# A change to a kernel

A Trainium2 kernel in raw Bass. Each change is traced through the code before it is run; then its result is given, and at the end why.

## The inputs

The reference program's inputs, by name, type and shape:

~~~text
L0_attn_x: float32 [4, 512, 256]
L0_attn_pre_norm_w: float32 [256]
L0_attn_w_a: float32 [256, 256]
L0_attn_w_i: float32 [256, 256]
L0_attn_w_v: float32 [256, 256]
L0_attn_out_proj_w: float32 [256, 256]
L0_attn_decay_bias: float32 [256]
L0_attn_ffn_norm_w: float32 [256]
L0_attn_w_gate_up: float32 [256, 2048]
L0_attn_w_down: float32 [1024, 256]
L0_ffn_w_router: float32 [256, 8]
L0_ffn_w_fc: float32 [8, 256, 256]
L0_ffn_w_proj: float32 [8, 256, 256]
~~~

## The kernel

This version passes the check below. Parts that the changes do not touch are left out, as marked.

~~~python
import concourse.bass as bass
from concourse import mybir
from contextlib import ExitStack
ALU = mybir.AluOpType
ACT = mybir.ActivationFunctionType
F32 = mybir.dt.float32
F32R = mybir.dt.float32r
F16 = mybir.dt.float16
BF16 = mybir.dt.bfloat16
I32 = mybir.dt.int32
U32 = mybir.dt.uint32
AX = mybir.AxisListType
P = 128
SCAN = 64
LN_EPS = 1e-5
RMS_EPS = 1e-6
DECAY_MIN = 1e-10
GAIN_MIN = 1e-4
LOW = -3.0e38
KB = 1024
class Chain:
    def __init__(self, eng, sem):
        self.eng, self.sem, self.n = eng, sem, 0
    def step(self, ins):
        ins.then_inc(self.sem, 1)
        self.n += 1
        self.eng.wait_ge(self.sem, self.n)
def recurrent_moe_block(nc, x, pre_norm_w, w_a, w_i, w_v, out_proj_w, decay_bias, ffn_norm_w,
                        w_gate_up, w_down, w_router, w_fc, w_proj, out):
    B, S, D = x.shape
    E = w_router.shape[1]
    FF = w_down.shape[0]
    K = D // P
    J = S // P
    T = B * J
    M = FF // P
    TOP = 2
    XG = 4
    YB = 4
    N = T * P
    ROW = D + E
    NB = (TOP * T * P - E) // P + E
# ... lines 43 to 45 left out
    xh_dram = nc.dram_tensor("xh_dram", [N + P, ROW], F32, kind="Internal").ap()
    xh_t = xh_dram[0:N, 0:D].rearrange("(b j p) d -> b p j d", p=P, j=J)
    acc_dram = [nc.dram_tensor(f"acc{u}_dram", [N + P, D], F32, kind="Internal").ap() for u in range(2)]
    acc_t = [a[0:N].rearrange("(b j p) d -> b p j d", p=P, j=J) for a in acc_dram]
    with ExitStack() as ctx:
        def sem(name):
            return ctx.enter_context(nc.semaphore(name))
        ROOM = 212000
        arena = ctx.enter_context(nc.sbuf_tensor("arena", [P, ROOM // 4], F32))
        ORIGIN = nc.sbuf_base - ROOM
        top = [0]
        def room(size):
            at = top[0]
            top[0] = (at + size + 31) // 32 * 32
            assert top[0] <= ROOM, top[0]
            return at
        SIZE = {F32: 4, F32R: 4, F16: 2, BF16: 2, I32: 4, U32: 4}
        def put(name, shape, dt=F32, at=None):
            size = SIZE[dt]
            for n in shape[1:]:
                size *= n
            at = room(size) if at is None else at
            return nc.alloc_sbuf_tensor_at(name, shape, dt, offset=ORIGIN + at)
        pre_w, ffn_w, bias = put("pre_w", [P, K]), put("ffn_w", [P, K]), put("bias", [P, K])
        ident, ones = put("ident", [P, P]), put("ones", [P, P])
        before, ones_bf = put("before", [P, P], BF16), put("ones_bf", [P, P], BF16)
# ... lines 72 to 90 left out
        def halves(name, shape, hi, lo):
            return put(name + "_hi", shape, F32R, hi), put(name + "_lo", shape, F32R, lo), put(name + "_raw", shape, F32, lo)
# ... lines 93 to 100 left out
        Wo = put("Wo", [P, K, D])
        hT = [(put(f"hT{u}_hi", [P, K, S], F32R, at), put(f"hT{u}_lo", [P, K, S], F32R, at + 4 * KB))
              for u, at in enumerate((Wpj_hi_at, Wpj_hi_at + 8 * KB))]
        slot_at = [room(8 * KB) for _ in range(3)]
        dec = [put(f"dec{b}", [P, K, S], F32, slot_at[b % 3]) for b in range(B)]
        gi = [put(f"gi{b}", [P, K, S], F32, slot_at[b % 3] + 4 * KB) for b in range(B)]
        cum_at = room(4 * KB)
        cum = put("cum", [P, K, S], F32, cum_at)
        X = [put(f"X{b}", [P, J, D]) for b in range(B)]
        h2T_at = [room(8 * KB), slot_at[1]]
        h2T = [(put(f"h2T{u}_hi", [P, K, S], F32R, at), put(f"h2T{u}_lo", [P, K, S], F32R, at + 4 * KB))
               for u, at in enumerate(h2T_at)]
        gu_at = room(4 * KB)
        gu = [put(f"gu{u}", [P, S], F32, gu_at + 2 * KB * u) for u in range(2)]
        guT_at = room(8 * KB)
        gain = [put(f"gain{b}", [P, K, S], F32, at) for b, at in enumerate((cum_at, gu_at, cum_at, guT_at))]
        guT = [(put(f"guT{u}_hi", [P, S], F32R, guT_at + 4 * KB * u),
                put(f"guT{u}_lo", [P, S], F32R, guT_at + 4 * KB * u + 2 * KB)) for u in range(2)]
        xhT = [put(f"xhT{u}", [P, K, S], F32, guT_at + 4 * KB * u) for u in range(2)]
        moe_at = room(20 * KB - 256)
        at_lane = put("at_lane", [P, TOP * T, P], F16, moe_at)
        zero = put("zero", [P, ROW], F32, moe_at)
        id_block = put("id_block", [P, TOP * T, NB + 1], F16, moe_at + 8 * KB)
        h2_first = put("h2_first", [P, J, D], F32, moe_at + 8 * KB + 2560)
        junk_first = put("junk_first", [P, J, D], BF16, moe_at + 8 * KB + 2560)
        over = [moe_at + 12 * KB + 2560]
        def small(name, shape, dt=F32):
            size = SIZE[dt]
            for n in shape[1:]:
                size *= n
            at = over[0]
            over[0] = (at + size + 31) // 32 * 32
            return put(name, shape, dt, at)
        logit, lg2, tmp = small("logit", [P, T, E]), small("lg2", [P, T, E]), small("tmp", [P, T, E])
        best, first = small("best", [P, TOP, T]), small("first", [P, TOP, T])
# ... lines 136 to 151 left out
        over = [moe_at]
        xg = [small(f"xg{u}", [P, ROW]) for u in range(XG)]
        xgT = [(small(f"xgT{u}_hi", [P, K, P], F32R), small(f"xgT{u}_lo", [P, K, P], F32R)) for u in range(2)]
        act_e = [small(f"act_e{u}", [P, D]) for u in range(2)]
        aT = [(small(f"aT{u}_hi", [P, K, P], F32R), small(f"aT{u}_lo", [P, K, P], F32R)) for u in range(2)]
        yb = [small(f"yb{u}", [P, D]) for u in range(YB)]
        assert over[0] <= moe_at + 20 * KB - 256
        h2 = [h2_first] + [put("h2", [P, J, D], F32, cum_at)] * (B - 1)
        junk = [junk_first] + [put("junk", [P, J, D], BF16, cum_at)] * (B - 1)
        ps = ctx.enter_context(nc.psum_tensor("ps", [P, 8, 512], F32))
        x_loaded = [sem(f"x_loaded{b}") for b in range(B)]
# ... lines 163 to 167 left out
        xh_stored = [sem(f"xh_stored{b}") for b in range(B)]
        xT_done, hT_hi, hT_split, xhT_copied = sem("xT_done"), sem("hT_hi"), sem("hT_split"), sem("xhT_copied")
        logit_done, logit_copied = sem("logit_done"), sem("logit_copied")
        q2_ready, q_ready = sem("q2_ready"), sem("q_ready")
        zero_row, zero_stored = sem("zero_row"), sem("zero_stored")
        x_copied = sem("x_copied")
        aiv_done, a_ready, ig_ready, iv_ready = sem("aiv_done"), sem("a_ready"), sem("ig_ready"), sem("iv_ready")
        square_ready, sqrt_ready, signal_ready, rec_ready = (sem("square_ready"), sem("sqrt_ready"),
                                                             sem("signal_ready"), sem("rec_ready"))
        o_done, x1_done, ssq_ready, rn2_ready = sem("o_done"), sem("x1_done"), sem("ssq_ready"), sem("rn2_ready")
        h2_ready, h2T_done, h2T_hi, h2T_split = sem("h2_ready"), sem("h2T_done"), sem("h2T_hi"), sem("h2T_split")
        gap_ready, prob_ready, w_tok_ready, w_tok_stored = (sem("gap_ready"), sem("prob_ready"), sem("w_tok_ready"),
                                                            sem("w_tok_stored"))
        both_ready, count_done, count_taken = sem("both_ready"), sem("count_done"), sem("count_taken")
        block_ready, lane_ready = sem("block_ready"), sem("lane_ready")
        slots_done, routed, experts_ready = sem("slots_done"), sem("routed"), sem("experts_ready")
# ... lines 184 to 194 left out
        def rows(w):
            return w.rearrange("(k p) n -> p k n", p=P)
# ... lines 197 to 205 left out
        FFN_FIRST, FFN_ALL = 6, len(pieces)
# ... lines 207 to 210 left out
        ALL = len(pieces)
        UNDER_SCAN, UNDER_ROUTING = ALL - 4, ALL - 1
        w_loaded = [sem(f"w_loaded{n}") for n in range(ALL)]
        TX, LOGIT = 0, 7
        T1, T2, FC, PJ = 2, 3, 6, 7
        DOWN = 4
        def rec_bank(b, n):
            return 2 + (6 * b + n) % 5
        def rec_taken(b, n):
            return (a_ready, ig_ready, iv_ready)[n // 2], K * b + n % 2 + 1
        FIRST = 4
        LAST = 19
        PROJECT = {5: 1, 9: 2, 15: 3}
        TURN = {6: 1, 12: 2, 18: 3}
        def first_block(d):
            return sum((3 if e == LAST else 2) + (e in PROJECT) + (e in TURN) for e in range(FIRST, d))
        def blocks_of(d):
            return range(first_block(d), first_block(d) + (3 if d == LAST else 2))
        def block_after(d):
            return first_block(d) + 2
        assert blocks_of(LAST)[-1] == NB - 1
        def added(i):
            return y_added[i % 2], 16 * (i // 2 + 1)
        def gu_bank(d):
            if d < FIRST:
                return 2 * ((d + 1) % 2)
            return 0 if d <= LAST else 2 * ((d - LAST) % 2)
        def gu_bank_before(d):
            for e in range(d - 1, -1, -1):
                if gu_bank(e) == gu_bank(d):
                    return e
            return None
        def gu_is_split(d):
            return (gu_split_pool, d + 1) if d < FIRST else (gu_split, d + 1 - FIRST)
        PRODUCTS = ((0, 0), (0, 1), (1, 0))
        block = ctx.enter_context(nc.Block())
        @block.sync
        def _(sp):
            def load_x(b):
                sp.dma_start(X[b][:, :, :], x_t[b]).then_inc(x_loaded[b], 16)
            def load_piece(n):
                sp.dma_start(pieces[n][1][2], pieces[n][0]).then_inc(w_loaded[n], 16)
# ... lines 253 to 264 left out
            sp.wait_ge(zero_row, 1)
            sp.dma_start(xh_dram[N:N + P], zero[:, :]).then_inc(zero_stored, 16)
            sp.dma_start(acc_dram[0][N:N + P], zero[:, 0:D]).then_inc(zero_stored, 16)
            sp.dma_start(acc_dram[1].rearrange("(n p) d -> p n d", p=P),
                         zero[:, None, 0:D].to_broadcast([P, T + 1, D])).then_inc(zero_stored, 16)
            sp.dma_start(acc_dram[0][0:N], x.rearrange("b s d -> (b s) d")).then_inc(x_copied, 16)
            sp.wait_ge(aiv_done, 6 * B)
            for n in range(UNDER_SCAN, UNDER_ROUTING):
                load_piece(n)
            sp.wait_ge(w_tok_ready, 1)
            sp.dma_start(xh_dram[0:N, D:ROW].rearrange("(t p) e -> p t e", p=P), w_tok[:, :, :]).then_inc(w_tok_stored, 16)
            sp.wait_ge(routed, 1)
            sp.wait_ge(experts_ready, 1)
            for n in range(UNDER_ROUTING, ALL):
# ... lines 279 to 288 left out
        def _(pe):
            def product(dst, lhs, rhs, start, stop, group=False):
                return nc.tensor.matmul(dst, lhs, rhs, start=start, stop=stop, skip_group_check=group)
            def keep_clock(n, bank):
                for _ in range(n):
                    nc.tensor.matmul(ps[:, bank, 0:P], ones_bf[:, :], before[:, :], start=True, stop=True)
            def transpose_tokens(src, bank, done):
                for k in range(K):
                    for j in range(J):
                        last = nc.tensor.transpose(ps[:, bank + k, j * P:(j + 1) * P],
                                                   src[:, j, k * P:(k + 1) * P], ident[:, :])
                last.then_inc(done, 1)
            def transpose_x(c):
                pe.wait_ge(xh_ready, c + 1)
                if c:
                    pe.wait_ge(xhT_copied, c)
                transpose_tokens(X[c], TX, xT_done)
            def logits(c):
                pe.wait_ge(xhT_copied, c + 1)
                if c == 0:
                    pe.wait_ge(router_loaded, 16)
                for j in range(J):
                    t = J * c + j
                    for k in range(K):
                        last = nc.tensor.matmul(ps[:, LOGIT, t * E:(t + 1) * E], xhT[c % 2][:, k, j * P:(j + 1) * P],
                                                Wr[:, k, :], start=k == 0, stop=k == K - 1)
                last.then_inc(logit_done, 1)
            def aiv(b, n):
                what, r = n // 2, n % 2
# ... lines 318 to 345 left out
            def transpose_h2(b, k):
                if k == 0:
                    pe.wait_ge(h2_ready, b + 1)
                    if b == 0:
                        pe.wait_ge(x1_done, J)
                    else:
                        pe.wait_ge(*[(gu_ready, d + 1) for d in TURN if TURN[d] == b][0])
                for j in range(J):
                    last = nc.tensor.transpose(ps[:, k, j * P:(j + 1) * P], h2[b][:, j, k * P:(k + 1) * P], ident[:, :])
                last.then_inc(h2T_done, 1)
            def count():
                pe.wait_ge(ig_ready, K * 2 + 1)
                pe.wait_ge(both_ready, 1)
                bothv = both[:, :, :].rearrange("p e t -> p (e t)")
                nc.tensor.matmul(ps[:, 6, 0:E * T], before[:, :], bothv, start=True, stop=True)
                nc.tensor.matmul(ps[:, 7, 0:E * T], ones_bf[:, :], bothv, start=True, stop=True).then_inc(count_done, 1)
            def slots():
                pe.wait_ge(a_ready, K * B)
                for k in range(TOP):
                    pe.wait_ge(block_ready, k + 1)
                    pe.wait_ge(lane_ready, 2 * k + 2)
                    for n in range(k * T, (k + 1) * T):
                        last = nc.tensor.matmul(ps[:, 6, 0:NB + 1], at_lane[:, n, :], id_block[:, n, :],
                                                start=n == 0, stop=n == TOP * T - 1)
                last.then_inc(slots_done, 1)
            def gate_up(d, side, part=None):
                b, m = divmod(d, M)
                if side == 0 and part in (None, 0):
                    if m == 0:
                        pe.wait_ge(h2T_split, K * (b + 1))
                    if b == 0 and m in (0, 4):
                        pe.wait_ge(w_lo, FFN_FIRST if m == 0 else FFN_ALL)
                    if d == 0:
                        pe.wait_ge(ig_ready, K * B)
                    if d - 1 in PROJECT:
                        pe.wait_ge(x1_done, J * (PROJECT[d - 1] + 1))
                    if d - 1 in TURN:
                        pe.wait_ge(h2T_split, K * (TURN[d - 1] + 1))
                    if d == LAST + 1:
                        pe.wait_ge(a_split, NB)
                    if gu_bank_before(d) is not None:
                        pe.wait_ge(gu_ready, gu_bank_before(d) + 1)
                col = side * FF + m * P
                steps = [(l, h, k) for l, h in PRODUCTS for k in range(K)]
                lo, hi = (0, len(steps)) if part is None else (3 * part, 3 * part + 3)
                for n in range(lo, hi):
                    l, h, k = steps[n]
                    last = product(ps[:, gu_bank(d) + side, :], Wgu[l][:, k, col:col + P], h2T[b % 2][h][:, k, :],
                                   n == 0, n == len(steps) - 1, part is not None)
                if hi == len(steps):
                    last.then_inc(g_done if side == 0 else u_done, 1)
            def down(d, js=range(J)):
                b, m = divmod(d, M)
                if js[0] == 0:
                    pe.wait_ge(*gu_is_split(d))
                    if m == 0 and b:
                        pe.wait_ge(down_added, b)
                    if m == 0 and b == 0:
                        pe.wait_ge(iv_ready, K * B)
                for j in js:
                    for n, (l, h) in enumerate(PRODUCTS):
                        last = product(ps[:, DOWN + j // 2, (j % 2) * D:(j % 2 + 1) * D],
                                       guT[d % 2][l][:, j * P:(j + 1) * P], Wd[h][:, m, :],
                                       m == 0 and j % 2 == 0 and n == 0, m == M - 1 and n == 2, True)
                if js[-1] == J - 1:
                    last.then_inc(down_done, 1)
# ... lines 412 to 434 left out
            output_projection(0, 0)
            output_projection(0, 1)
            for n in range(2, 6):
                aiv(2, n)
            transpose_h2(0, 0)
            transpose_h2(0, 1)
            aiv(3, 0)
            count()
            for n in range(1, 6):
                aiv(3, n)
            for d in range(FIRST):
                gate_up(d, 0)
                gate_up(d, 1)
                if d:
                    down(d - 1)
                if d == 0:
                    slots()
            pe.wait_ge(experts_ready, 1)
            sets = [[pe.alloc_register(f"expert{s}_{v}") for v in range(XG)] for s in range(2)]
            expert = {}
            def load_experts(i):
                n = min(XG, NB - i)
                regs = sets[i // XG % 2][:n]
                pe.reg_load(regs, expert_u[0:1, i:i + n])
                for v, reg in enumerate(regs):
                    expert[i + v] = pe.snap(reg, min_val=0, max_val=E - 1)
            def block_transpose(bank, src, done):
                for k in range(K):
                    last = nc.tensor.transpose(ps[:, bank, k * P:(k + 1) * P], src[:, k * P:(k + 1) * P], ident[:, :])
                last.then_inc(done, 1)
            def layer(bank, lhs, w, v, done):
                for n, (l, h) in enumerate(PRODUCTS):
                    for k in range(K):
                        last = product(ps[:, bank, 0:D], lhs[l][:, k, :], w[h][:, v, k, :],
                                       n + k == 0, n == 2 and k == K - 1)
                last.then_inc(done, 1)
            def expert_in(i):
                if i < NB:
                    pe.wait_ge(xg_loaded[i % XG], 16 * (i // XG + 1))
                    if i:
                        pe.wait_ge(xg_split, i)
                    else:
                        pe.wait_ge(gu_ready, FIRST - 1)
                    block_transpose(T1, xg[i % XG], t1_done)
                if 0 <= i - 2 < NB:
                    if i == 2:
                        pe.wait_ge(we_lo, ALL - FFN_ALL)
                    pe.wait_ge(a_split, i - 1)
                    if i - 2:
                        pe.wait_ge(y_ready, i - 2)
                    else:
                        pe.wait_ge(count_taken, 1)
                    layer(PJ, aT[i % 2], Wpj, expert[i - 2], pj_done)
            def expert_out(i):
# ... lines 489 to 493 left out
                if i < NB:
# ... lines 495 to 497 left out
                    else:
                        pe.wait_ge(routed, 1)
                        pe.wait_ge(we_lo, 4)
                    layer(FC, xgT[i % 2], Wfc, expert[i], fc_done)
# ... lines 502 to 543 left out
        def _(act):
            A = nc.scalar
            def weights_hi(n):
                if n == UNDER_SCAN:
                    act.wait_ge(aiv_done, 6 * B)
                act.wait_ge(w_loaded[n], 16)
                A.activation(pieces[n][1][0], pieces[n][1][2], ACT.Copy).then_inc(w_hi, 1)
            def normalise_x(c):
                act.wait_ge(rstd_ready, c + 1)
                for j in range(J):
                    t = J * c + j
                    last = A.activation(X[c][:, j, :], X[c][:, j, :], ACT.Identity, scale=rn1[:, t:t + 1],
                                        bias=nb1[:, t:t + 1])
                last.then_inc(xh_ready, 1)
            def store_xh(c):
                act.wait_ge(xh_ready, c + 1)
                act.dma_start(xh_t[c], X[c][:, :, :]).then_inc(xh_stored[c], 16)
            def split_h(c):
                act.wait_ge(xT_done, c + 1)
                if c == 0:
                    act.wait_ge(small_loaded, 48)
                if c >= 2:
                    act.wait_ge(aiv_done, 6 * (c - 1))
                for k in range(K):
                    A.activation(hT[c % 2][0][:, k, :], ps[:, TX + k, :], ACT.Copy,
                                 scale=pre_w[:, k:k + 1]).then_inc(hT_hi, 1)
            def copy_xh(c):
                act.wait_ge(hT_split, K * (c + 1))
                if c >= 2:
                    act.wait_ge(logit_done, c - 1)
                A.activation(xhT[c % 2][:, :, :], ps[:, TX:TX + 2, :], ACT.Copy).then_inc(xhT_copied, 1)
            def decay(b, r):
                act.wait_ge(aiv_done, 6 * b + r + 1)
                if b == 3:
                    act.wait_ge(o_done, 2)
                A.activation(dec[b][:, r, :], ps[:, rec_bank(b, r), :], ACT.Sigmoid, bias=bias[:, r:r + 1]).then_inc(a_ready, 1)
                act.wait_ge(a_ready, K * b + r + 1)
                if b == 2:
                    act.wait_ge(rec_ready, r + 1)
                if b == 3:
                    act.wait_ge(logit_done, 3)
                A.activation(gain[b][:, r, :], dec[b][:, r, :], ACT.Square).then_inc(square_ready, 1)
            def input_gate(b, r):
                act.wait_ge(aiv_done, 6 * b + 3 + r)
                A.activation(gi[b][:, r, :], ps[:, rec_bank(b, 2 + r), :], ACT.Sigmoid).then_inc(ig_ready, 1)
            def gains(b):
                for r in range(K):
                    act.wait_ge(square_ready, K * b + r + 1)
                    A.activation(gain[b][:, r, :], gain[b][:, r, :], ACT.Sqrt, scale=-1.0,
                                 bias=one[:, 0:1]).then_inc(sqrt_ready, 1)
            def squares(b):
                for j in range(J):
                    act.wait_ge(x1_done, J * b + j + 1)
                    last = A.activation(junk[b][:, j, :], X[b][:, j, :], ACT.Square, accum_out=ssq[:, J * b + j:J * b + j + 1])
                last.then_inc(ssq_ready, 1)
            def normalise(b):
                act.wait_ge(rn2_ready, b + 1)
                for j in range(J):
                    last = A.activation(h2[b][:, j, :], X[b][:, j, :], ACT.Copy, scale=rn2[:, J * b + j:J * b + j + 1])
                last.then_inc(h2_ready, 1)
            def split_h2(b):
                if b >= 2:
                    act.wait_ge(u_done, M * (b - 1))
                for k in range(K):
                    act.wait_ge(h2T_done, K * b + k + 1)
                    A.activation(h2T[b % 2][0][:, k, :], ps[:, k, :], ACT.Copy,
                                 scale=ffn_w[:, k:k + 1]).then_inc(h2T_hi, 1)
            def probabilities():
                act.wait_ge(gap_ready, 1)
                for k, sign in enumerate((1.0, -1.0)):
                    A.activation(prob[:, k, :], gap[:, :], ACT.Sigmoid, scale=sign).then_inc(prob_ready, 1)
            def gate(d):
                act.wait_ge(g_done, d + 1)
                if d >= 2:
                    act.wait_ge(*gu_is_split(d - 2))
                else:
                    act.wait_ge(signal_ready, K + d + 1)
                A.activation(gu[d % 2][:, :], ps[:, gu_bank(d), :], ACT.Silu).then_inc(sg_ready, 1)
            def split_gu(d):
                act.wait_ge(gu_ready, d + 1)
                if d >= 2:
                    act.wait_ge(down_done, d - 1)
                if d < 2:
                    act.wait_ge(logit_done, B)
                    act.wait_ge(signal_ready, K * B)
                A.activation(guT[d % 2][0][:, :], gu[d % 2][:, :], ACT.Copy).then_inc(gu_hi, 1)
            flat = "p k n -> p (k n)"
            def block_in(i):
                act.wait_ge(t1_done, i + 1)
                if i >= 2:
                    act.wait_ge(fc_done, i - 1)
                A.activation(xgT[i % 2][0][:, :, :].rearrange(flat), ps[:, T1, 0:D], ACT.Copy).then_inc(xg_hi, 1)
            def block_y(i):
                act.wait_ge(pj_done, i + 1)
                act.wait_ge(p_ready, i + 1)
                if i >= YB:
                    act.wait_ge(*added(i - YB))
                A.activation(yb[i % YB][:, :], ps[:, PJ, 0:D], ACT.Copy,
                             scale=p_slot[:, i % 4:i % 4 + 1]).then_inc(y_ready, 1)
            def block_middle(i):
                act.wait_ge(t2_done, i + 1)
                if i >= 2:
                    act.wait_ge(pj_done, i - 1)
                A.activation(aT[i % 2][0][:, :, :].rearrange(flat), ps[:, T2, 0:D], ACT.Copy).then_inc(a_hi, 1)
            def block_relu(i):
                act.wait_ge(fc_done, i + 1)
                if i >= 2:
                    act.wait_ge(t2_done, i - 1)
                A.activation(act_e[i % 2][:, :], ps[:, FC, 0:D], ACT.Relu).then_inc(relu_done, 1)
# ... lines 653 to 656 left out
            for n in range(3):
                weights_hi(n)
            normalise_x(0)
            store_xh(0)
# ... lines 661 to 668 left out
            split_h(1)
            gains(0)
            copy_xh(1)
            store_xh(2)
# ... lines 673 to 680 left out
            copy_xh(3)
            weights_hi(3)
            squares(0)
            weights_hi(4)
            weights_hi(5)
            normalise(0)
            decay(2, 0)
            decay(2, 1)
            input_gate(2, 0)
            input_gate(2, 1)
            weights_hi(6)
            split_h2(0)
            decay(3, 0)
            decay(3, 1)
            probabilities()
            input_gate(3, 0)
            input_gate(3, 1)
            gains(1)
            gains(2)
            weights_hi(7)
            weights_hi(8)
            gains(3)
            for n in range(9, 13):
                weights_hi(n)
            for d in range(FIRST):
                gate(d)
                split_gu(d)
                if d < 3:
                    weights_hi(UNDER_SCAN + d)
            weights_hi(ALL - 1)
            for d in range(FIRST, B * M):
                if d <= LAST:
                    for v, i in enumerate(blocks_of(d)):
                        block_in(i)
                        if v == 0 and d > FIRST:
                            split_gu(d - 1)
                        if i >= 2:
                            block_y(i - 2)
                        if v == 0:
                            gate(d)
                        if i >= 1:
                            block_middle(i - 1)
                        block_relu(i)
                        if v == 0 and d - 1 in PROJECT:
                            squares(PROJECT[d - 1])
                        if v == 1 and d in TURN:
                            normalise(TURN[d])
                else:
                    if d == LAST + 1:
                        split_gu(d - 1)
# ... lines 731 to 744 left out
        def _(dve):
            chain = Chain(dve, dve_chain)
            V = nc.vector
            def statistics(c):
                dve.wait_ge(x_loaded[c], 16)
                for t in range(J * c, J * (c + 1)):
                    last = V.bn_stats(stats[:, t, :], X[c][:, t % J, :])
                chain.step(last)
                for t in range(J * c, J * (c + 1)):
                    last = V.bn_aggr(mv[:, t, :], stats[:, t, :])
                chain.step(last)
                V.tensor_scalar(negm[:, J * c:J * (c + 1)], mv[:, J * c:J * (c + 1), 0], -1.0, None, ALU.mult)
                V.tensor_scalar(tv[:, J * c:J * (c + 1)], mv[:, J * c:J * (c + 1), 1], 1.0 + RMS_EPS,
                                LN_EPS * RMS_EPS, ALU.mult, ALU.add).then_inc(var_ready, 1)
            def normalise_x(c):
                dve.wait_ge(rstd_ready, c + 1)
                for j in range(J):
                    t = J * c + j
                    last = V.tensor_scalar(X[c][:, j, :], X[c][:, j, :], mv[:, t, 0:1], rn1[:, t:t + 1],
                                           ALU.subtract, ALU.mult)
                last.then_inc(xh_ready, 1)
            def split_h(c):
                for k in range(K):
                    dve.wait_ge(hT_hi, K * c + k + 1)
                    V.scalar_tensor_tensor(out=hT[c % 2][1][:, k, :], in0=ps[:, TX + k, :], scalar=pre_w[:, k:k + 1],
                                           in1=hT[c % 2][0][:, k, :].bitcast(F32), op0=ALU.mult,
                                           op1=ALU.subtract).then_inc(hT_split, 1)
            def scales():
                chain.step(V.tensor_scalar(q2[:, :], mv[:, :, 1], LN_EPS, None, ALU.add))
                chain.step(V.reciprocal(qt[:, :], q2[:, :]))
                chain.step(V.tensor_tensor(qt[:, :], qt[:, :], mv[:, :, 1], ALU.mult))
                V.tensor_scalar(q2[:, :], qt[:, :], RMS_EPS, None, ALU.add).then_inc(q2_ready, 1)
            def gated_value(b, r):
                dve.wait_ge(ig_ready, K * b + r + 1)
                dve.wait_ge(aiv_done, 6 * b + 5 + r)
                V.tensor_tensor(gi[b][:, r, :], gi[b][:, r, :], ps[:, rec_bank(b, 4 + r), :], ALU.mult).then_inc(iv_ready, 1)
            def signal(b, r):
                dve.wait_ge(sqrt_ready, K * b + r + 1)
                dve.wait_ge(iv_ready, K * b + r + 1)
                V.scalar_tensor_tensor(out=gi[b][:, r, :], in0=gain[b][:, r, :], scalar=GAIN_MIN, in1=gi[b][:, r, :],
                                       op0=ALU.max, op1=ALU.mult).then_inc(signal_ready, 1)
            def cumulate(b, r):
                dve.wait_ge(square_ready, K * b + r + 1)
                dve.wait_ge(signal_ready, K * (2 if b == 1 else b) + r + 1)
                if b >= 2:
                    dve.wait_ge(h2T_done, K * b)
                chain.step(V.tensor_scalar(dec[b][:, r, :], dec[b][:, r, :], DECAY_MIN, None, ALU.max))
                chain.step(V.tensor_tensor_scan(cum[:, r, :], restart[:, :], dec[b][:, r, :], 0.0, ALU.max, ALU.mult))
            def recur(b, r):
                chain.step(V.scalar_tensor_tensor(out=gi[b][:, r, :], in0=cum[:, r, :], scalar=1.0, in1=gi[b][:, r, :],
                                                  op0=ALU.min, op1=ALU.mult))
                V.tensor_tensor_scan(dec[b][:, r, :], dec[b][:, r, :], gi[b][:, r, :], 0.0,
                                     ALU.mult, ALU.add).then_inc(rec_ready, 1)
            def add_residual(b, side):
                dve.wait_ge(q_ready, 1)
                dve.wait_ge(xh_stored[b], 16)
                dve.wait_ge(o_done, 2 * b + side + 1)
                for j in (2 * side, 2 * side + 1):
                    V.scalar_tensor_tensor(out=X[b][:, j, :], in0=X[b][:, j, :], scalar=q[:, J * b + j:J * b + j + 1],
                                           in1=ps[:, side, (j % 2) * D:(j % 2 + 1) * D],
                                           op0=ALU.mult, op1=ALU.add).then_inc(x1_done, 1)
            def split_h2(b):
                for k in range(K):
                    dve.wait_ge(h2T_hi, K * b + k + 1)
                    V.scalar_tensor_tensor(out=h2T[b % 2][1][:, k, :], in0=ps[:, k, :], scalar=ffn_w[:, k:k + 1],
                                           in1=h2T[b % 2][0][:, k, :].bitcast(F32), op0=ALU.mult,
                                           op1=ALU.subtract).then_inc(h2T_split, 1)
            def take_logits():
                dve.wait_ge(logit_done, B)
                ins = V.tensor_copy(logit[:, :, :], ps[:, LOGIT, 0:T * E].rearrange("p (t e) -> p t e", e=E))
                ins.then_inc(logit_copied, 1)
# ... lines 816 to 837 left out
            def take_counts():
                dve.wait_ge(count_done, 1)
                flat = "p e t -> p (e t)"
                before_ps, count_ps = ps[:, 6, 0:E * T], ps[:, 7, 0:E * T]
                chain.step(V.tensor_tensor_scan(upto[:, :, :].rearrange(flat), ones[:, :], count_ps, 0.0,
                                                ALU.mult, ALU.add))
                chain.step(V.tensor_tensor(upto[:, :, :].rearrange(flat), upto[:, :, :].rearrange(flat), count_ps,
                                           ALU.subtract))
                V.tensor_tensor(slot[:, :, :].rearrange(flat), upto[:, :, :].rearrange(flat), before_ps, ALU.add)
                ins = V.tensor_reduce(cnt_e[:, :], count_ps.rearrange("p (e t) -> p e t", t=T), AX.X, ALU.add)
                ins.then_inc(count_taken, 1)
            def place_tokens():
                dve.wait_ge(count_taken, 1)
                chain.step(V.tensor_scalar(cnt_i[:, :], cnt_e[:, :], float(P - 1), None, ALU.add))
                chain.step(V.tensor_scalar(nblk_i[:, :], cnt_i[:, :], 7, None, ALU.logical_shift_right))
                chain.step(V.tensor_copy(nblk[:, :], nblk_i[:, :]))
                chain.step(V.tensor_tensor_scan(blk_end[:, :], ones[:, 0:E], nblk[:, :], 0.0, ALU.mult, ALU.add))
                chain.step(V.tensor_tensor(shift[:, :], blk_end[:, :], nblk[:, :], ALU.subtract))
                chain.step(V.scalar_tensor_tensor(out=shift[:, :], in0=shift[:, :], scalar=float(P),
                                                  in1=upto[:, :, 0], op0=ALU.mult, op1=ALU.subtract))
                chain.step(V.tensor_tensor(slot[:, :, :], slot[:, :, :], shift[:, :, None].to_broadcast([P, E, T]),
                                           ALU.add))
                for k in range(TOP):
                    last = V.tensor_tensor(picked[:, k, :, :], mask[:, k, :, :],
                                           slot[:, :, :].rearrange("p e t -> p t e"), ALU.mult)
                chain.step(last)
                chain.step(V.tensor_reduce(slot_f[:, :], picked[:, :, :, :].rearrange("p k t e -> p (k t) e"),
                                           AX.X, ALU.add))
                chain.step(V.tensor_copy(slot_i[:, :], slot_f[:, :]))
                V.tensor_scalar(hi_i[:, :], slot_i[:, :], 7, None, ALU.logical_shift_right)
                chain.step(V.tensor_scalar(lo_i[:, :], slot_i[:, :], P - 1, None, ALU.bitwise_and))
                V.tensor_copy(hi_f[:, :], hi_i[:, :])
                chain.step(V.tensor_copy(lo_f[:, :], lo_i[:, :]))
            def blocks(k):
                tb = [P, T, NB + 1]
                mine = slice(k * T, (k + 1) * T)
                chain.step(V.tensor_tensor(at_block[:, mine, :], lane16[:, None, 0:NB + 1].to_broadcast(tb),
                                           hi_f[:, mine, None].to_broadcast(tb), ALU.is_equal))
                V.tensor_tensor(id_block[:, mine, :], at_block[:, mine, :],
                                token[:, :, None].to_broadcast(tb), ALU.mult).then_inc(block_ready, 1)
            def lanes(part):
                if part == 0:
                    dve.wait_ge(zero_stored, 48)
                n = TOP * T // 4
                mine = slice(part * n, (part + 1) * n)
                V.tensor_tensor(at_lane[:, mine, :], lane16[:, None, :].to_broadcast([P, n, P]),
                                lo_f[:, mine, None].to_broadcast([P, n, P]), ALU.is_equal).then_inc(lane_ready, 1)
            def experts():
                be = [P, NB + 1, E]
                chain.step(V.tensor_tensor(past[:, :, :], blk_end[:, None, :].to_broadcast(be),
                                           lane[:, 0:NB + 1, None].to_broadcast(be), ALU.is_le))
                chain.step(V.tensor_reduce(expert_f[:, :], past[:, :, :], AX.X, ALU.add))
                V.tensor_scalar(expert_u[:, :], expert_f[:, :], float(E - 1), None, ALU.min)
                V.tensor_scalar(one_of[:, :, 0], past[:, :, 0], -1.0, 1.0, ALU.mult, ALU.add)
                V.tensor_tensor(one_of[:, :, 1:E], past[:, :, 0:E - 1], past[:, :, 1:E],
                                ALU.subtract).then_inc(experts_ready, 1)
            def token_weights():
                dve.wait_ge(prob_ready, TOP)
                for k in range(TOP):
                    last = V.tensor_tensor(prob[:, k, :], prob[:, k, :], q2[:, :], ALU.mult)
                chain.step(last)
                te = [P, T, E]
                V.tensor_tensor(tmp[:, :, :], mask[:, 0, :, :], prob[:, 0, :, None].to_broadcast(te), ALU.mult)
                chain.step(V.tensor_tensor(lg2[:, :, :], mask[:, 1, :, :], prob[:, 1, :, None].to_broadcast(te),
                                           ALU.mult))
                V.tensor_tensor(w_tok[:, :, :], tmp[:, :, :], lg2[:, :, :], ALU.add).then_inc(w_tok_ready, 1)
            def block_list():
                dve.wait_ge(slots_done, 1)
                chain.step(V.tensor_scalar(row_of[:, :], ps[:, 6, 0:NB + 1], 0.0, lane_p[:, 0:1], ALU.is_equal,
                                           ALU.mult))
                V.scalar_tensor_tensor(out=gather_u[:, :], in0=ps[:, 6, 0:NB + 1], scalar=float(N), in1=row_of[:, :],
                                       op0=ALU.add, op1=ALU.add).then_inc(routed, 1)
            def weights_lo(n):
                dve.wait_ge(w_hi, n + 1)
                hi, lo, raw = pieces[n][1]
                V.tensor_tensor(lo, raw, hi.bitcast(F32), ALU.subtract).then_inc(we_lo, 1)
            def up(d):
                dve.wait_ge(sg_ready, d + 1)
                dve.wait_ge(u_done, d + 1)
                V.tensor_tensor(gu[d % 2][:, :], gu[d % 2][:, :], ps[:, gu_bank(d) + 1, :],
                                ALU.mult).then_inc(gu_ready, 1)
            def split_gu(d):
                dve.wait_ge(gu_hi, d + 1)
                V.tensor_tensor(guT[d % 2][1][:, :], gu[d % 2][:, :], guT[d % 2][0][:, :].bitcast(F32),
                                ALU.subtract).then_inc(gu_split, 1)
            def take_down(b):
                dve.wait_ge(h2_ready, b + 1)
                dve.wait_ge(down_done, M * (b + 1))
                for side in range(2):
                    two = X[b][:, 2 * side:2 * side + 2, :].rearrange("p j d -> p (j d)")
                    last = V.tensor_tensor(two, two, ps[:, DOWN + side, :], ALU.add)
                last.then_inc(down_added, 1)
            def add_down(b):
                dve.wait_ge(acc_added[b], 32)
                dve.wait_ge(down_done, M * (b + 1))
                for side in range(2):
                    two = X[b][:, 2 * side:2 * side + 2, :].rearrange("p j d -> p (j d)")
                    V.tensor_tensor(two, two, ps[:, DOWN + side, :], ALU.add).then_inc(out_ready, 1)
            def block_weight(i):
                dve.wait_ge(t1_done, i + 1)
                if i >= 2:
                    dve.wait_ge(p_ready, i - 1)
                if i >= 4:
                    dve.wait_ge(y_ready, i - 3)
                V.scalar_tensor_tensor(out=picks[:, i % 2, :], in0=xg[i % XG][:, D:ROW], scalar=1.0,
                                       in1=one_of[:, i, :], op0=ALU.mult, op1=ALU.mult,
                                       accum_out=p_slot[:, i % 4:i % 4 + 1]).then_inc(p_ready, 1)
            flat = "p k n -> p (k n)"
            def block_in(i):
                dve.wait_ge(xg_hi, i + 1)
                V.tensor_tensor(xgT[i % 2][1][:, :, :].rearrange(flat), ps[:, T1, 0:D],
                                xgT[i % 2][0][:, :, :].rearrange(flat).bitcast(F32), ALU.subtract).then_inc(xg_split, 1)
            def block_square(i):
                dve.wait_ge(relu_done, i + 1)
                V.tensor_tensor(act_e[i % 2][:, :], ps[:, FC, 0:D], act_e[i % 2][:, :], ALU.mult).then_inc(act_ready, 1)
            def block_middle(i):
                dve.wait_ge(a_hi, i + 1)
                V.tensor_tensor(aT[i % 2][1][:, :, :].rearrange(flat), ps[:, T2, 0:D],
                                aT[i % 2][0][:, :, :].rearrange(flat).bitcast(F32), ALU.subtract).then_inc(a_split, 1)
# ... lines 957 to 968 left out
            split_h(1)
            gated_value(0, 0)
            gated_value(0, 1)
            normalise_x(3)
            scales()
            signal(0, 0)
            signal(0, 1)
            cumulate(0, 0)
            recur(0, 0)
            split_h(2)
            cumulate(0, 1)
            recur(0, 1)
            split_h(3)
            gated_value(1, 0)
            gated_value(1, 1)
            add_residual(0, 0)
            add_residual(0, 1)
            take_logits()
            top_two()
            gated_value(2, 0)
            gated_value(2, 1)
            take_counts()
            place_tokens()
            split_h2(0)
            blocks(0)
            blocks(1)
            gated_value(3, 0)
            gated_value(3, 1)
            token_weights()
            lanes(0)
            lanes(1)
            lanes(2)
            lanes(3)
            experts()
            signal(1, 0)
            signal(1, 1)
            signal(2, 0)
            signal(2, 1)
            signal(3, 0)
            signal(3, 1)
            for d in range(FIRST):
                up(d)
                if d == 0:
                    block_list()
                if d < 3:
                    weights_lo(FFN_ALL + 2 * d)
                    weights_lo(FFN_ALL + 2 * d + 1)
            weights_lo(ALL - 2)
            weights_lo(ALL - 1)
            for d in range(FIRST, B * M):
                if d <= LAST:
                    for v, i in enumerate(blocks_of(d)):
                        block_in(i)
                        if v == 0 and d - 1 in PROJECT:
                            add_residual(PROJECT[d - 1], 1)
                        if v == 0 and d > FIRST:
                            split_gu(d - 1)
                        if v == 1:
                            up(d)
                        if i >= 1:
                            block_middle(i - 1)
                        block_square(i)
                        block_weight(i)
                        if d == 4:
# ... lines 1033 to 1041 left out
                        if d in (13, 14) and v == 1:
                            recur(3, d - 13)
                else:
                    if d == LAST + 1:
                        split_gu(d - 1)
                        block_middle(NB - 1)
                    up(d)
                    split_gu(d)
                b, m = divmod(d, M)
# ... lines 1051 to 1064 left out
        def _(pool):
            chain = Chain(pool, pool_chain)
            G = nc.gpsimd
# ... lines 1068 to 1084 left out
            def root_x(c):
                pool.wait_ge(var_ready, c + 1)
                mine = slice(J * c, J * (c + 1))
                chain.step(G.tensor_tensor(rn1[:, mine], tv[:, mine], minus_half[:, mine], ALU.pow))
                G.tensor_tensor(nb1[:, mine], rn1[:, mine], negm[:, mine], ALU.mult).then_inc(rstd_ready, 1)
            def root_q():
                pool.wait_ge(q2_ready, 1)
                G.tensor_tensor(q[:, :], q2[:, :], half[:, :], ALU.pow).then_inc(q_ready, 1)
            def root_h2(b):
                pool.wait_ge(ssq_ready, b + 1)
                mine = slice(J * b, J * (b + 1))
                chain.step(G.tensor_scalar(sn[:, mine], ssq[:, mine], 1.0 / D, RMS_EPS, ALU.mult, ALU.add))
                G.tensor_tensor(rn2[:, mine], sn[:, mine], minus_half[:, mine], ALU.pow).then_inc(rn2_ready, 1)
            def weights_lo(n):
                pool.wait_ge(w_hi, n + 1)
                hi, lo, raw = pieces[n][1]
                G.tensor_tensor(lo, raw, hi.bitcast(F32), ALU.subtract).then_inc(w_lo, 1)
            def split_gu(d):
                pool.wait_ge(gu_hi, d + 1)
                G.tensor_tensor(guT[d % 2][1][:, :], gu[d % 2][:, :], guT[d % 2][0][:, :].bitcast(F32),
                                ALU.subtract).then_inc(gu_split_pool, 1)
            def gather(i):
                if i >= XG:
                    pool.wait_ge(t1_done, i - XG + 1)
                    pool.wait_ge(p_ready, i - XG + 1)
                pool.indirect_dma_start(out=xg[i % XG][:, :], out_offset=None, in_=xh_dram,
                                        in_offset=bass.IndirectOffsetOnAxis(ap=gather_u[:, i:i + 1], axis=0)
                                        ).then_inc(xg_loaded[i % XG], 16)
            def scatter(i):
                pool.wait_ge(y_ready, i + 1)
                if i >= 2:
                    pool.wait_ge(*added(i - 2))
                pool.indirect_dma_start(out=acc_dram[i % 2], in_=yb[i % YB][:, :], in_offset=None, compute_op=ALU.add,
                                        out_offset=bass.IndirectOffsetOnAxis(ap=gather_u[:, i:i + 1], axis=0)
                                        ).then_inc(y_added[i % 2], 16)
            def add_sum(u, b):
                pool.dma_start(X[b][:, :, :], acc_t[u][b], accum_op=ALU.add).then_inc(acc_added[b], 16)
            root_x(0)
            for n in range(3):
                weights_lo(n)
            for c in range(1, B):
                root_x(c)
            root_q()
            root_h2(0)
            for n in range(3, 9):
                weights_lo(n)
            for d in range(FIRST):
                split_gu(d)
            pool.wait_ge(routed, 1)
            for c in range(B):
                pool.wait_ge(xh_stored[c], 16)
            pool.wait_ge(w_tok_stored, 16)
            pool.wait_ge(zero_stored, 48)
            for i in range(XG):
                gather(i)
            pool.wait_ge(x_copied, 16)
            for d in range(FIRST, LAST + 1):
                for v, i in enumerate(blocks_of(d)):
                    if i + XG < NB:
                        gather(i + XG)
                    if i >= 3:
                        scatter(i - 3)
                    if v == 0 and d - 1 in PROJECT:
                        root_h2(PROJECT[d - 1])
                if d in PROJECT or d in TURN:
                    i = block_after(d)
                    if i + XG < NB:
                        gather(i + XG)
                    if i >= 3:
                        scatter(i - 3)
            for i in range(NB - 3, NB):
                scatter(i)
            for i in (NB - 2, NB - 1):
                pool.wait_ge(*added(i))
            pool.wait_ge(h2_ready, B)
            add_sum(0, B - 1)
            for b in range(B - 1):
                pool.wait_ge(down_added, b + 1)
                add_sum(0, b)
            for b in (B - 1, 0, 1, 2):
                pool.wait_ge(acc_added[b], 16)
                add_sum(1, b)
_INS = ["L0_attn_x", "L0_attn_pre_norm_w", "L0_attn_w_a", "L0_attn_w_i", "L0_attn_w_v", "L0_attn_out_proj_w",
        "L0_attn_decay_bias", "L0_attn_ffn_norm_w", "L0_attn_w_gate_up", "L0_attn_w_down", "L0_ffn_w_router",
        "L0_ffn_w_fc", "L0_ffn_w_proj"]
_OUTS = [((4, 512, 256), "float32")]
def kernel(**inputs):
# ... lines 1172 to 1177 left out
    for name in _INS:
        a = _np.ascontiguousarray(inputs[name])
        arrays[f"in_{name}_dram"] = a
        args.append(nc.dram_tensor(f"in_{name}_dram", a.shape, _mybir.dt.from_np(a.dtype), kind="ExternalInput").ap())
    for i, (shape, dtype) in enumerate(_OUTS):
        dt = _mybir.dt.from_np(_np.dtype(dtype))
        args.append(nc.dram_tensor(f"out_{i}_dram", shape, dt, kind="ExternalOutput").ap())
# ... lines 1185 to 1189 left out
~~~

## The check

Each version is built for the chip and then run in the instruction-level simulator with its race detector on. The run must end, and the outputs must be finite and agree with the reference within bounds. A version can fail by a data race, a semaphore race, a deadlock, NaN or inf, wrong values, a read of memory that it has not written, or a refusal by the build. The simulator fills memory that was never written with NaN and refuses most reads of bytes that still belong to an earlier tile. The race detector takes semaphore waits and drains, with what follows from them, as order. Queue order serves between TensorE's matmuls and transposes, except in the row-tile case below; on another engine it does not order a compute instruction's write after an earlier compute instruction's read, whatever the distance. It also counts as data races, when nothing orders them, two engines on one PSUM bank and 32-partition quadrant, reads included; two matmuls from different row tiles of one tiling mode into one bank and quadrant; and two Pool instructions in which different Q7 cores both read or both write the same 16 partitions, the cores being counted from each operand's start partition. A wait on an engine's compute instruction covers its earlier compute instructions. Most reads of SBUF or PSUM bytes last written under another tensor's name are refused, padding included.

## Change 1, to the kernel above

~~~diff
--- before.py
+++ after.py
@@ -447,7 +447,7 @@
                 gate_up(d, 1)
                 if d:
                     down(d - 1)
-                if d == 0:
+                if d == 1:
                     slots()
             pe.wait_ge(experts_ready, 1)
             sets = [[pe.alloc_register(f"expert{s}_{v}") for v in range(XG)] for s in range(2)]
@@ -695,18 +695,24 @@
             probabilities()
             input_gate(3, 0)
             input_gate(3, 1)
-            gains(1)
-            gains(2)
+            for b in range(1, B):
+                gains(b)
             weights_hi(7)
             weights_hi(8)
-            gains(3)
-            for n in range(9, 13):
-                weights_hi(n)
             for d in range(FIRST):
                 gate(d)
+                if d == 0:
+                    weights_hi(9)
+                    weights_hi(10)
                 split_gu(d)
-                if d < 3:
-                    weights_hi(UNDER_SCAN + d)
+                if d == 0:
+                    weights_hi(11)
+                    weights_hi(12)
+                if d == 1:
+                    weights_hi(13)
+                    weights_hi(14)
+                if d == 2:
+                    weights_hi(15)
             weights_hi(ALL - 1)
             for d in range(FIRST, B * M):
                 if d <= LAST:
@@ -990,31 +996,34 @@
             take_counts()
             place_tokens()
             split_h2(0)
+            gated_value(3, 0)
+            gated_value(3, 1)
             blocks(0)
             blocks(1)
-            gated_value(3, 0)
-            gated_value(3, 1)
-            token_weights()
+            for b in (1, 3):
+                signal(b, 0)
+                signal(b, 1)
             lanes(0)
             lanes(1)
+            up(0)
             lanes(2)
             lanes(3)
+            up(1)
+            token_weights()
             experts()
-            signal(1, 0)
-            signal(1, 1)
+            block_list()
+            weights_lo(9)
+            up(2)
+            weights_lo(10)
+            weights_lo(11)
+            weights_lo(12)
+            up(3)
+            weights_lo(13)
+            weights_lo(14)
             signal(2, 0)
             signal(2, 1)
-            signal(3, 0)
-            signal(3, 1)
-            for d in range(FIRST):
-                up(d)
-                if d == 0:
-                    block_list()
-                if d < 3:
-                    weights_lo(FFN_ALL + 2 * d)
-                    weights_lo(FFN_ALL + 2 * d + 1)
-            weights_lo(ALL - 2)
-            weights_lo(ALL - 1)
+            weights_lo(15)
+            weights_lo(16)
             for d in range(FIRST, B * M):
                 if d <= LAST:
                     for v, i in enumerate(blocks_of(d)):
@@ -1130,13 +1139,14 @@
                 weights_lo(n)
             for d in range(FIRST):
                 split_gu(d)
-            pool.wait_ge(routed, 1)
-            for c in range(B):
-                pool.wait_ge(xh_stored[c], 16)
-            pool.wait_ge(w_tok_stored, 16)
-            pool.wait_ge(zero_stored, 48)
-            for i in range(XG):
-                gather(i)
+                if d == 2:
+                    pool.wait_ge(routed, 1)
+                    for c in range(B):
+                        pool.wait_ge(xh_stored[c], 16)
+                    pool.wait_ge(w_tok_stored, 16)
+                    pool.wait_ge(zero_stored, 48)
+                    for i in range(XG):
+                        gather(i)
             pool.wait_ge(x_copied, 16)
             for d in range(FIRST, LAST + 1):
                 for v, i in enumerate(blocks_of(d)):
~~~

### Trace

1. The diff in order.
- PE: `slots()` moves from `d == 0` to `d == 1`, so it follows `gate_up(1, ·)` and `down(0)`. It touches bank 6, `at_lane`, `id_block` and `slots_done`.
- ACT, gains: `gains(1..3)` become one loop ahead of `weights_hi(7)` and `weights_hi(8)`. It touches `gain[b]` and `sqrt_ready`.
- ACT, weights: `weights_hi(9..15)` are spread around `gate(d)` and `split_gu(d)` for d = 0..2. It touches weight pieces and `w_hi`.
- DVE: `gated_value(3, ·)` goes ahead of `blocks`. `signal(1)` and `signal(3)` go ahead of `lanes`, while `signal(2)` goes after `up(3)`. `up(0..3)`, `token_weights`, `experts`, `block_list` and `weights_lo(9..16)` are interleaved. It touches `signal_ready`, `gu`, `gu_ready`, `we_lo` and `routed`.
- Pool: the waits and the four `gather(i)` move inside the `split_gu` loop at d = 2.

2. Constants. The output shape is (4, 512, 256), so B = 4, S = 512, D = 256, K = 2 and J = 4. `FIRST` is 4. The old loop `weights_lo(FFN_ALL + 2 * d)` and the new literals 9..16 agree if `FFN_ALL` is 9 and `ALL` is 17. Then `UNDER_SCAN` is 13 and `UNDER_ROUTING` is 16. The ACT order of `weights_hi` is still 7, 8, 9, ..., 15, 16, so the counts `w_hi >= n + 1` keep naming the right piece.

3. ACT gains. Does `gains(3)` ahead of `weights_hi(7)` wait for anything later on its own queue? It waits `act.wait_ge(square_ready, K * b + r + 1)`, up to 8, and the squares come from `decay(3, ·)`, which ACT issues earlier. `sqrt_ready` therefore reaches 8 without help from other new code. This place closes on that `decay`.

4. DVE, `gated_value(3, ·)` ahead of `blocks`. It needs `ig_ready` 7 and 8, from `input_gate(3, ·)` on ACT, and `aiv_done` up to 24, from PE. In the printed PE order `count()` sits after `aiv(3, 0)` and waits `both_ready`. DVE's `take_counts()` waits `count_done` and comes before `gated_value(3, 0)` in both versions. `blocks` only feeds `slots()`, which PE now reaches later, so no cycle arises here. The body of `aiv` is partly left out and is not relied on.

5. DVE, `signal` in the new order. `signal(b, r)` waits `sqrt_ready` and `iv_ready` of at least `K * b + r + 1`, then increments `signal_ready` by one. Values by hand:
- `signal(0, 0)` and `signal(0, 1)` give 1 and 2.
- `signal(1, 0)` and `signal(1, 1)` give 3 and 4.
- `signal(3, 0)` and `signal(3, 1)` give 5 and 6. They wait `sqrt_ready` 7 and 8, which step 3 supplies.
- `signal(2, 0)` and `signal(2, 1)` give 7 and 8, but only after `up(3)`, `weights_lo(13)` and `weights_lo(14)`.
The counts no longer follow b, so every consumer that waits on a number has to be checked.

6. Consumer `gate(d)`, d < 2: `act.wait_ge(signal_ready, K + d + 1)`, that is 3 and 4. These still mean `signal(1, 0)` and `signal(1, 1)`. They have finished reading `gain[1]`, which lies at `gu_at` under `gu[0]` and `gu[1]`. The overwrite of `gain[1]` by Silu closes on this wait.

7. Consumer `split_gu(d)` on ACT, d < 2: `act.wait_ge(signal_ready, K * B)`, that is 8. The diff leaves this line alone. Who brings the count to 8? By step 5 only `signal(2, 1)`. Is that reachable while ACT stands there?
- DVE after the signals: `lanes(0)`, `lanes(1)`, `up(0)`. `up(0)` waits `sg_ready` 1 and `u_done` 1. ACT's `gate(0)` needs `g_done` 1 and `signal_ready` 3, and PE's `gate_up(0, ·)` supplies the products. Its waits on `h2T_split` 2, `w_lo` 6 and `ig_ready` 8 are met by work already issued. So `up(0)` runs and `gu_ready` is 1.
- DVE then runs `lanes(2)` and `lanes(3)`, whose `zero_stored` wait belongs to part 0 only, and reaches `up(1)`, with `dve.wait_ge(sg_ready, d + 1)`, that is 2.
- ACT after `gate(0)`: `weights_hi(9)` and `weights_hi(10)`, then `split_gu(0)`. `gu_ready` 1 is met and `logit_done` 4 is met, but `signal_ready` is 6 and 8 is wanted.
- The second `sg_ready` increment comes from `gate(1)`, which ACT issues after `split_gu(0)`.
So ACT waits for `signal(2, 1)`, DVE cannot pass `up(1)` until `gate(1)`, and `gate(1)` stands behind ACT's wait.

8. Can another increment of `signal_ready` break the cycle? The `then_inc(signal_ready, 1)` in `signal` is the only one printed, and the former version made exactly eight such calls for its `K * B`. The old DVE order put all of them before the first `up`, which is what made the wait reachable. The left-out DVE lines that run earlier would have to issue `signal` for b = 2 a second time, which nothing printed suggests.

9. The other engines at that point. PE finishes `gate_up(1, ·)` into banks 0 and 1 (`gu_bank(1)` is 0, with no predecessor). It then waits in `down(0)` for `gu_split_pool` 1. Pool waits in `split_gu(0)` for `gu_hi` 1, which ACT's stuck `split_gu(0)` would give. SP waits for `w_tok_ready`, from `token_weights()`, now behind `up(1)`. None of them can move ACT or DVE.

10. `slots()` behind `down(0)`: it adds a link through `gu_split_pool`. `block_list()` waits `slots_done` after `up(1)`, so this move by itself forms no cycle, but it is never reached. The Pool move, with `routed` waited for after `split_gu(2)`, likewise comes after the stop.

11. A later worry, for completeness. `cumulate(1, r)` waits `signal_ready` 5 and 6, which used to mean that `signal(2, r)` had read `gain[2]` at `cum_at`; those numbers now come from `signal(3, ·)`. The affected code lies past `FIRST`, so the run does not get there. Before the stop, step 6 shows the moved `gu` overwrite is ordered, and `lanes(0)` still waits `zero_stored` 48 before writing over `zero`. No earlier race appears in the printed lines.

12. Weighing. The cycle in step 7 depends on fixed per-engine order and counts, 6 against 8, so it holds on every schedule. The possible ordering fault in step 11 sits behind it. The forecast is a run that never ends, with ACT in `split_gu(0)` and DVE in `up(1)`.

Verdict before the run: it deadlocks (chance of passing: 3 in 100).

### Result

The version deadlocked.

~~~text
DeadlockException: Deadlock detected!
simulate(): machine quiescent with 11 timeline(s) still parked — deadlock:
  Core 0: ACT waits for DVE, DVE waits for ACT.
  Core 0: ACT is stuck at I-3662 (Activation, kernel.py:629): signal_ready (Sem137) is 6 and must be >= 8. DVE I-4703 (TensorScalarPtr, kernel.py:790) would add 1, but comes 25 instructions after I-4662, where DVE is stuck; 1 more instruction would add to it.
  Core 0: DVE is stuck at I-4662 (EventSemaphore, just before kernel.py:923): sg_ready (Sem161) is 1 and must be >= 2. ACT I-3669 (Activation, kernel.py:621) would add 1, but comes 4 instructions after I-3662, where ACT is stuck; 30 more instructions would add to it.
  Core 0: PE is stuck at I-616 (EventSemaphore, just before kernel.py:291): gu_split_pool (Sem167) is 0 and must be >= 1. PL I-5413 (TensorTensor, kernel.py:1113) would add 1, but PL is stuck at it; 3 more instructions would add to it.
  Core 0: PL is stuck at I-5413 (TensorTensor, kernel.py:1113): gu_hi (Sem163) is 0 and must be >= 
~~~

## Trying a fix

Step 7 found this cycle: ACT's `split_gu(0)` sees `signal_ready` at 6 and wants 8, while DVE's `up(1)` sees `sg_ready` at 1 and wants 2. The repair must wait for signal block 3, now calls 5 and 6, and also mend step 11's shifted counts in `cumulate`.

~~~diff
--- before.py
+++ after.py
@@ -626,5 +626,5 @@
                 if d < 2:
                     act.wait_ge(logit_done, B)
-                    act.wait_ge(signal_ready, K * B)
+                    act.wait_ge(signal_ready, K * (B - 1))
                 A.activation(guT[d % 2][0][:, :], gu[d % 2][:, :], ACT.Copy).then_inc(gu_hi, 1)
             flat = "p k n -> p (k n)"
@@ -792,5 +792,5 @@
             def cumulate(b, r):
                 dve.wait_ge(square_ready, K * b + r + 1)
-                dve.wait_ge(signal_ready, K * (2 if b == 1 else b) + r + 1)
+                dve.wait_ge(signal_ready, K * (B - 1 if b else 0) + r + 1)
                 if b >= 2:
                     dve.wait_ge(h2T_done, K * b)
~~~

Count 6 covers both reads of `gain[3]`, the only gain under `guT[0]`, so `gate(1)` follows and frees `up(1)`. Counts 7 and 8 in `cumulate` cover `signal(2, r)` for blocks 1 and 2, and `signal(3, r)` for block 3. All eight signals precede the likely calls of `cumulate(1, r)`. The `slots_done`, `routed` and `w_hi` chains close on paper. The main risk is an overlay or a consumer in left-out lines; passing is likelier than not. Chance of passing: 76 in 100.

The patched version passed the check.

The run confirms that with count 6 the cycle is gone and no race replaces it; the patched version was not run on a chip. The first hunk cures the fault and gives up no part of the change. The try's "and also mend step 11's shifted counts" is too strong: for a call behind `signal(2, ·)` the first `chain.step` in `cumulate` already orders the scan, so the run does not show that the second hunk is needed. Its call sites were a guess at left-out lines.

## Why change 1 failed

The deciding rule comes from the code and the message: each engine stops at its own unmet wait, so the increments that a wait needs must not stand behind a wait that itself depends on the waiting engine going on. Here the last two increments of `signal_ready` stood behind `up(1)`, which needs `gate(1)`, and `gate(1)` stood behind ACT's wait for 8. Before the change every `signal` call preceded the first `up`, which protected these lines. A chip would hang as well; the Trainium skill's page on debugging hangs names unsatisfiable semaphore waits as a cause. Not run on a chip.

The trace in hindsight. Steps 5, 7 and 9 decided it and hold. Step 8 leans on left-out DVE lines, and the message settles it: only I-4703 and one more instruction could still add to `signal_ready`. Step 11's doubt about `cumulate(1, r)`, whose call is in left-out lines, was never reached in the failing run. The patched version changes that wait as well, so its pass does not test the old number. The printed code speaks against the doubt: before the scan writes `cum`, the `chain.step` on `dec` in `cumulate` waits for a DVE instruction that, if the call lies past `FIRST` as step 11 takes it, is later than `signal(2, ·)`, and by the check's rule that wait covers the earlier ones.

To carry over. When calls that increment a counting semaphore are moved within their queue, list every wait on that semaphore and check that its number can be reached without the engine that waits going on past that wait. Then check that the number still stands for the access that the wait protects, or that other order covers that access.
